# A change to a kernel

A Trainium2 kernel in raw Bass. Each change is traced through the code before it is run; then its result is given, and at the end why.

## The inputs

The reference program's inputs, by name, type and shape:

~~~text
x: float32 [8, 256, 1024]
itok_B_2_6: int32 [8]
L0_cond_W_gate: float32 [2752, 1024]
L0_cond_W_up: float32 [2752, 1024]
L0_cond_W_down: float32 [1024, 2752]
L0_cond_A_gate: float32 [1, 16, 16, 1024]
L0_cond_B_gate: float32 [1, 16, 2752, 16]
L0_cond_A_up: float32 [1, 16, 16, 1024]
L0_cond_B_up: float32 [1, 16, 2752, 16]
L0_cond_A_down: float32 [1, 16, 16, 2752]
L0_cond_B_down: float32 [1, 16, 1024, 16]
L0_ffn_gate_w: float32 [8, 1024]
L0_ffn_base_w: float32 [1024, 1024]
L0_ffn_base_b: float32 [1024]
L0_ffn_lora_A: float32 [8, 16, 1024]
L0_ffn_lora_B: float32 [8, 1024, 16]
~~~

## The kernel

This version passes the check below. Parts that the changes do not touch are left out, as marked.

~~~python
import concourse.bass as bass
import numpy as np
from concourse import mybir
from contextlib import ExitStack
P = 128
BATCH, SEQ, H = 8, 256, 1024
F = 2752
IDS, RANK = 16, 16
EXPERTS = 8
ER = EXPERTS * RANK
TOK = 512
CHUNKS = BATCH * SEQ // TOK
KT = H // P
FT = F // P
FREM = F - FT * P
# ... lines 16 to 22 stand in the diff
S_LOW = S_DOWN + 3 * KT
S_BASE = S_LOW + 1
SLABS = S_BASE + KT
RING = 3
# ... lines 27 to 38 stand in the diff
    with ctx:
        def sb(name, shape, dt):
            return ctx.enter_context(nc.sbuf_tensor(name, shape, dt))
        def sem(name):
            return ctx.enter_context(nc.semaphore(name))
        xs = sb("xs", [P, 2, KT, TOK], f32r)
        dn = sb("dn", [P, 2, KT, TOK], f32r)
        act = sb("act", [P, 2, FT, TOK], f32r)
        act_rem = sb("act_rem", [P, TOK], f32r)
        slab = sb("slab", [P, RING, 2 * SLAB], f32r)
        raw = sb("raw", [P, RING, SLAB], fp32)
        b_raw = sb("b_raw", [P, 1024], fp32)
        b_st = sb("b_st", [P, 1024], f32r)
        r_mv = sb("r_mv", [P, 2, TOK], f32r)
        phl = sb("phl", [P, 2, TOK], f32r)
        x_stage = sb("x_stage", [P, 2, TOK], fp32)
        res = sb("res", [P, 2, TOK], fp32)
        s_sb = sb("s_sb", [P, TOK], fp32)
        a_sb = sb("a_sb", [P, TOK], fp32)
        route = sb("route", [P, 4, EXPERTS, RANK], fp32)
# ... lines 59 to 70 stand in the diff
        mf = sb("mf", [P, 4, 8], fp32)
        eq = sb("eq", [P, 2, 4, 8], fp32)
        wt = sb("wt", [P, 5, 4], fp32)
        ids = sb("ids", [1, BATCH + 2], i32)
# ... lines 75 to 84 stand in the diff
        hi_done, slab_ready, slab_used = sem("hi_done"), sem("slab_ready"), sem("slab_used")
# ... lines 86 to 91 stand in the diff
        down_done, dn_hi, dn_ready = sem("down_done"), sem("dn_hi"), sem("dn_ready")
        gl_ready, low_ready, lg_done, gap_ready, exp_done = sem("gl_ready"), sem("low_ready"), sem("lg_done"), sem("gap_ready"), sem("exp_done")
        route_step, route_ready, wt_done = sem("route_step"), sem("route_ready"), sem("wt_done")
        wl_raw, wl_hi, wl_ready = sem("wl_raw"), sem("wl_hi"), sem("wl_ready")
        out_done, out_evac = sem("out_done"), sem("out_evac")
        res_full = [sem("res_full0"), sem("res_full1")]
        stored = [sem("stored0"), sem("stored1")]
        passed = {e: sem(f"passed_{e}") for e in ("pool", "dve", "sp")}
        block = ctx.enter_context(nc.Block())
        def is_low(s):
            return s % SLABS in (S_AGU, S_ADN)
        def arrivals(s):
            return sum(q % RING == s % RING and not is_low(q) for q in range(s + 1))
        ARRIVALS = [sum(q % RING == i and not is_low(q) for q in range(SLABS)) for i in range(RING)]
        def eight(t, n=P):
            return t.rearrange("p (k n) -> p k n", n=n)
        def plane(t, n):
# ... lines 109 to 122 stand in the diff
                sp.dma_start(raw[:, slot % RING], src).then_inc(raw_full[slot % RING], 16)
# ... lines 124 to 139 stand in the diff
                    sp.wait_ge(slab_ready, c * SLABS + (s - (RING - 1)))
# ... lines 141 to 147 stand in the diff
                    for b, a in enumerate(which):
                        sp.dma_start(b_raw[b * 64:(b + 1) * 64, 0:width], src(a)).then_inc(b_full, 16)
                def b_group(g):
                    return lambda a: b_gu[bass.ds(a, 1), :, bass.ds(g * (GROUP * 256) + 256, GROUP * 256)].rearrange("a p n -> (a p) n")
                load_b(None, lambda a: b_gu[bass.ds(a, 1), :, 0:256].rearrange("a p n -> (a p) n"), 256)
                slabs(2, 3)
                load_b(1, b_group(0), GROUP * 256)
# ... lines 155 to 165 left out
                with sp.Fori(0, KT // 2) as i:
                    for j in range(2):
                        sp.wait_ge(x_ready, c * KT + i * 2 + (KT + j - 1))
                        sp.dma_start(x_stage[:, j], x_t[bass.ds(c + 1, 1), bass.ds(i * 2 + j, 1)].rearrange("a b p n -> (a b p) n"))\
                            .then_inc(xst_full[j], 16)
                        slabs(3, 51 + 3 * j, i * 6)
                sp.wait_ge(b_ready, c * LB + (FT + 1 + KT))
# ... lines 173 to 188 stand in the diff
                    pool.sem_inc(passed["pool"], 1)
                def load_res(m):
                    pool.dma_start(res[:, m % 2], x_t[bass.ds(c, 1), m].rearrange("a p n -> (a p) n")).then_inc(res_full[m % 2], 16)
                def store(m):
                    pool.wait_ge(out_evac, c * KT + (m + 1))
                    pool.sem_inc(passed["pool"], 1)
                    pool.dma_start(out[bass.ds(c, 1), m].rearrange("a p n -> (a p) n"), res[:, m % 2]).then_inc(stored[m % 2], 16)
# ... lines 196 to 212 left out
        def agu_raw(i, b):
            return eight(raw[:, i, b * KT * 32:(b + 1) * KT * 32], 32)
        def adn(i, b, half):
            at = b * 32 + half * 16
            return eight(slab[:, i, 0:(FT + 1) * 64], 64)[:, :, at:at + 16]
        def adn_raw(i, b):
            return eight(raw[:, i, b * (FT + 1) * 16:(b + 1) * (FT + 1) * 16], 16)
        @block.scalar
# ... lines 221 to 234 stand in the diff
                if s >= RING:
                    ae.wait_ge(slab_used, c * SLABS + turn * per_turn + (s - (RING - 1)))
                if s % SLABS == S_AGU:
                    rnd(agu(i, 0, 0), agu_raw(i, 0))
                    last = rnd(agu(i, 1, 0), agu_raw(i, 1))
                elif s % SLABS == S_ADN:
                    rnd(adn(i, 0, 0), adn_raw(i, 0))
                    last = rnd(adn(i, 1, 0), adn_raw(i, 1))
                else:
                    last = rnd(slab[:, i, 0:SLAB], raw[:, i])
                last.then_inc(hi_done, 1)
            def x_high(k, stage, use):
                ae.wait_ge(xst_full[stage], use)
                rnd(tile(xs, 0, k), x_stage[:, stage]).then_inc(x_hi, 1)
# ... lines 249 to 263 stand in the diff
                for w in range(2):
                    for rows, toks in HALVES:
                        last = rnd(r_mv[rows, w, toks], ps_t[w][rows, toks])
# ... lines 267 to 276 stand in the diff
                    if not (last_group and k == GROUP - 1):
                        nxt = (k + 1) % GROUP
                        ae.wait_ge(b_full, c * (B_LOADS * 32) + g * 32 + 32 * (2 + (f0 + 1) // GROUP))
                        rnd(b_st[:, nxt * 256:(nxt + 1) * 256], b_raw[:, nxt * 256:(nxt + 1) * 256]).then_inc(b_hi, 1)
                    ae.wait_ge(gate_done, c * FT + g * GROUP + (f0 + 1))
                    ae.activation(s_sb[:], bank[2 * k][:], ACT.Silu).then_inc(silu_done, 1)
                    hi(c, 6 + 2 * f0, g, 6)
                    ae.wait_ge(gu_evac, c * GU_EVAC + g * GROUP + (f0 + 4))
                    rnd(tile(act, 0, f0 if last_group else g * GROUP + k), a_sb[:]).then_inc(act_hi, 1)
                with ae.Fori(0, GROUPS - 1) as g:
                    for k in range(GROUP):
# ... lines 288 to 295 stand in the diff
                for rows, toks in HALVES:
                    last = rnd(r_mv[rows, 0, toks], ps_td[rows, toks])
                last.then_inc(r_hi, 1)
                with ae.Fori(0, KT // 2) as i:
                    for j in range(2):
# ... lines 301 to 307 stand in the diff
                b_high(c, 0, 1024, B_LOADS)
                ae.wait_ge(slab_used, c * SLABS + (S_LOW + 1))
                ae.copy(gl_sb, ps_gl[0:2 * EXPERTS, :]).then_inc(gl_ready, 1)
                ae.copy(s_sb[:], ps_low[:]).then_inc(low_ready, 1)
                hi(c, 72)
                hi(c, 73)
                ae.wait_ge(gap_ready, c + 1)
                ae.activation(wt[:, 1], wt[:, 0], ACT.Exp).then_inc(exp_done, 1)
                hi(c, 74)
                hi(c, 75)
                ae.wait_ge(wl_raw, c + 1)
                rnd(phl[:, 0], a_sb[:]).then_inc(wl_hi, 1)
                for s in range(76, SLABS + RING):
                    hi(c, s)
                ae.wait_ge(out_done, c * KT + KT)
        @block.vector
# ... lines 324 to 340 stand in the diff
                if s % SLABS == S_AGU:
                    low_part(agu(i, 0, 1), agu_raw(i, 0), agu(i, 0, 0))
                    last = low_part(agu(i, 1, 1), agu_raw(i, 1), agu(i, 1, 0))
                elif s % SLABS == S_ADN:
                    low_part(adn(i, 0, 1), adn_raw(i, 0), adn(i, 0, 0))
                    last = low_part(adn(i, 1, 1), adn_raw(i, 1), adn(i, 1, 0))
                else:
                    last = low_part(slab[:, i, SLAB:], raw[:, i], slab[:, i, 0:SLAB])
                last.then_inc(slab_ready, 1)
            def x_low(k, stage, n):
                ve.wait_ge(x_hi, n)
                low_part(tile(xs, 1, k), x_stage[:, stage], tile(xs, 0, k)).then_inc(x_ready, 1)
            def b_rows(at, width, count, src):
                ve.wait_ge(b_hi, count)
                b = b_st[:, at:at + width]
                ve.scalar_tensor_tensor(b, b.bitcast(fp32), col[:, 1:2], b_raw[:, src], ALU.mult, ALU.add).then_inc(b_ready, 1)
# ... lines 357 to 387 stand in the diff
                    if not (last_group and k == GROUP - 1):
# ... lines 389 to 399 stand in the diff
                with ve.Fori(0, GROUPS - 1) as g:
                    for k in range(GROUP):
# ... lines 402 to 407 stand in the diff
                ve.wait_ge(r_hi, c * 2 + 2)
                halves = r_rows(0, ps_td)
                halves[0].then_inc(dn_ready, 1)
                halves[1].then_inc(r_ready, 1)
                with ve.Fori(0, KT // 2) as i:
                    for j in range(2):
# ... lines 414 to 418 left out
                        low_part(tile(dn, 1, i * 2 + j), bank[j][:], tile(dn, 0, i * 2 + j)).then_inc(dn_ready, 1)
                        lo(c, 50 + 3 * j, i, 6)
                ve.wait_ge(b_hi, c * LB + LB)
                low_part(r_mv[:].rearrange("p a n -> p (a n)"), b_raw[:], b_st[:]).then_inc(b_ready, 1)
# ... lines 423 to 432 left out
                for t in range(4):
                    last = ve.max(mx[:, t], lg[:, t])
                step(last)
                ve.tensor_tensor(wt[:, 0], mx[:, :, 1], mx[:, :, 0], ALU.subtract).then_inc(gap_ready, 1)
                for t in range(4):
# ... lines 438 to 444 stand in the diff
                ve.wait_ge(exp_done, c + 1)
                step(ve.tensor_scalar(wt[:, 2], wt[:, 1], 1.0, None, ALU.add))
                step(ve.reciprocal(wt[:, 4], wt[:, 2]))
                step(ve.tensor_scalar(wt[:, 3], wt[:, 4], 2.0, None, ALU.mult))
                step(ve.tensor_tensor(wt[:, 4], wt[:, 3], wt[:, 1], ALU.mult))
                for n in range(2):
                    last = ve.tensor_tensor(eq[:, n], eq[:, n], wt[:, 3 + n].rearrange("p (t a) -> p t a", a=1).to_broadcast([P, 4, EXPERTS]), ALU.mult)
# ... lines 452 to 454 left out
                ve.tensor_copy(route[:].rearrange("p t e r -> p (t e) r"), weights).then_inc(route_ready, 1)
# ... lines 456 to 459 left out
                ve.wait_ge(low_ready, c + 1)
                ve.tensor_tensor(a_sb[:], s_sb[:], ps_wt[:], ALU.mult).then_inc(wl_raw, 1)
                ve.wait_ge(wl_hi, c + 1)
                low_part(phl[:, 1], a_sb[:], phl[:, 0]).then_inc(wl_ready, 1)
                lo(c, 76)
# ... lines 465 to 471 stand in the diff
                lo(c, 77)
                evacuate(2)
                evacuate(3)
                lo(c, 78)
                evacuate(4)
# ... lines 477 to 482 left out
        def _(pe):
            def three(ps, w_hi, w_lo, m_hi, m_lo, start, stop=False):
                pe.matmul(ps, w_hi, m_hi, start=start, stop=False)
                pe.matmul(ps, w_hi, m_lo, start=False, stop=False)
                return pe.matmul(ps, w_lo, m_hi, start=False, stop=stop)
# ... lines 488 to 519 stand in the diff
                    for w, done in ((0, gate_done), (1, up_done)):
                        s = S_GATE + 2 * f0 + w
                        slab_is_ready(s, g, 6)
                        i = s % RING
                        ps = bank[2 * k + w][:]
# ... lines 525 to 530 stand in the diff
                with pe.Fori(0, GROUPS - 1) as g:
                    for k in range(GROUP):
# ... lines 533 to 538 stand in the diff
                for f in range(FT):
                    if f == FT - 1:
# ... lines 541 to 551 stand in the diff
                        for part in range(3):
                            s = S_DOWN + 3 * j + part
                            slab_is_ready(s, ii, 6)
                            i = s % RING
# ... lines 556 to 561 stand in the diff
                                last = pe.matmul(ps, slab_tile(i, 1, t), act_rem[:], start=False, stop=False)
                            last.then_inc(slab_used, 1)
# ... lines 564 to 570 stand in the diff
                    if k == KT - 1:
                        pe.wait_ge(dn_ready, c * DN + DN)
                    for half in range(2):
                        pe.matmul(ps_gl[0:2 * EXPERTS, :], gw[:, k], dn[:, half, k], start=(k + half == 0), stop=(k == KT - 1 and half == 1))
                    last = three(ps_low[:], slab_tile(i, 0, k), slab_tile(i, 1, k), dn[:, 0, k], dn[:, 1, k], k == 0, k == KT - 1)
                last.then_inc(slab_used, 1)
                def base(m):
# ... lines 578 to 602 stand in the diff
                pe.wait_ge(b_ready, c * LB + LB)
                for m in range(4):
                    experts(m)
                for m in range(4, KT):
                    base(m)
                    experts(m)
_OUT = (CHUNKS, KT, P, TOK)
def _layouts(x, itok, w_gate, w_up, w_down, a_gate, b_gate, a_up, b_up, a_down, b_down, gate_w, base_w, base_b, lora_a, lora_b):
    def stat(w):
        o, i = w.shape
        return w.reshape(o // P, P, i // P, P).transpose(0, 3, 2, 1)
    whole = FT * P
    gate, up = stat(w_gate[:whole]), stat(w_up[:whole])
    gu = np.stack([gate, up], 1).reshape(2 * FT, P, KT, P)
    rem = stat(np.concatenate([w_gate[whole:], w_up[whole:]]))
    down = np.zeros((H, 3 * SLAB), np.float32)
    down[:, :whole] = w_down[:, :whole]
    down[:, whole:whole + FREM] = down[:, whole + FREM:whole + 2 * FREM] = w_down[:, whole:]
    down = stat(down).reshape(KT, P, 3, KT, P).transpose(0, 2, 1, 3, 4).reshape(3 * KT, P, KT, P)
    low = stat(lora_a.reshape(ER, H))
    w_stream = np.concatenate([rem, gu, down, low, stat(base_w)]).reshape(-1, P, SLAB)
    def a_tiles(a):
        n, r, i = a.shape
        return a.reshape(n, r, i // P, P).transpose(0, 3, 2, 1)
    a_gu = np.concatenate([a_tiles(a_gate[0]), a_tiles(a_up[0])], 3).reshape(IDS, P, KT * 32)
    dnr = a_down[0][:, :, whole:]
    a_dn = a_tiles(np.concatenate([a_down[0][:, :, :whole], dnr, dnr], 2)).reshape(IDS, P, (FT + 1) * RANK)
    bg, bu, bd = (b[0].transpose(0, 2, 1) for b in (b_gate, b_up, b_down))
    b_gu = np.zeros((IDS, RANK, FT + 1, 2, P), np.float32)
    b_gu[:, :, 0, 0, :FREM], b_gu[:, :, 0, 1, FREM:] = bg[:, :, whole:], bu[:, :, whole:]
# ... lines 633 to 644 stand in the diff
def _constants():
    r = np.arange(P)
    batch, j, rank = r // 64, r // RANK % 4, r % RANK
    q_batch, q_which, q_rank = r // 64, r // RANK % 2, r % RANK
    same = (q_batch[:, None] == batch) & (q_rank[:, None] == rank)
    c_gu = np.concatenate([0.5 * (same & (q_which[:, None] == w)) for w in range(2)], 1)
    d = np.arange(64)
    c_dn = 0.5 * ((d // 32)[:, None] == batch) * ((d % RANK)[:, None] == rank)
    cols = np.stack([-(j % 2), -(j // 2)], 1)
# ... lines 654 to 661 stand in the diff
    from concourse.bass_utils import run_bass_kernel_spmd as _run
# ... lines 663 to 669 stand in the diff
    out = nc.dram_tensor("out_0", _OUT, _mybir.dt.float32, kind="ExternalOutput").ap()
    build(nc, **args, out=out)
    r = _run(nc, [{f"in_{k}": v for k, v in arrays.items()}], core_ids=[0])
    got = r.results[0]["out_0"]
    return got.transpose(0, 3, 1, 2).reshape(BATCH, SEQ, H)
~~~

## The check

Each version is built for the chip and then run in the instruction-level simulator with its race detector on. The run must end, and the outputs must be finite and agree with the reference within bounds. A version can fail by a data race, a semaphore race, a deadlock, NaN or inf, wrong values, a read of memory that it has not written, or a refusal by the build. The simulator fills memory that was never written with NaN and refuses most reads of bytes that still belong to an earlier tile.

## Change 1, to the kernel above

~~~diff
--- before.py
+++ after.py
@@ -16,7 +16,7 @@
 GROUP = 3
 GROUPS = FT // GROUP
 SLAB = KT * P
-S_AGU, S_REM = 0, 1
+S_REM, S_AGU = 0, 1
 S_GATE = 2
 S_ADN = S_GATE + 2 * FT
 S_DOWN = S_ADN + 1
@@ -27,12 +27,15 @@
 W_REM, W_GATE, W_DOWN = 0, 1, 1 + 2 * FT
 W_LOW = W_DOWN + 3 * KT
 W_BASE = W_LOW + 1
+C_GU, C_DN, C_GATE = 0, 2 * P, 3 * P
+K_COL, K_SUM, K_IOTA, K_BIAS = P, P + 2, P + 2 + EXPERTS, P + 2 + 2 * EXPERTS
+K_COLS = K_BIAS + KT
 LB = 1 + FT + KT + 1
 B_LOADS = 1 + GROUPS + 2
-GU_EVAC = FT + 3
+GU_EVAC = FT + 5
 DN = KT + 2
 ROUTE = 11
-def build(nc, w_stream, a_gu, a_dn, b_gu, b_dn, lora_b, gate_w, bias, x_t, idx, c_gu, c_dn, ident, cols, sum16, iota, out):
+def build(nc, w_stream, a_gu, a_dn, b_gu, b_dn, lora_b, to_split, kept, x_t, idx, out):
     fp32, f32r, i32, u32 = mybir.dt.float32, mybir.dt.float32r, mybir.dt.int32, mybir.dt.uint32
     ALU, ACT = mybir.AluOpType, mybir.ActivationFunctionType
     ctx = ExitStack()
@@ -59,12 +62,13 @@
         gl_sb = route[0:2 * EXPERTS].rearrange("p a e r -> p (a e r)")
         cgu = sb("cgu", [P, 2, P], f32r)
         cdn = sb("cdn", [64, P], f32r)
-        idn = sb("idn", [P, P], fp32)
+        kept_sb = sb("kept_sb", [P, K_COLS], fp32)
         gw = sb("gw", [P, KT, 2 * EXPERTS], f32r)
-        bias_sb = sb("bias_sb", [P, KT], fp32)
-        col = sb("col", [P, 2], fp32)
-        s16 = sb("s16", [2 * EXPERTS, EXPERTS], fp32)
-        io = sb("io", [P, EXPERTS], fp32)
+        idn = kept_sb[:, 0:P]
+        col = kept_sb[:, K_COL:K_COL + 2]
+        s16 = kept_sb[0:2 * EXPERTS, K_SUM:K_SUM + EXPERTS]
+        io = kept_sb[:, K_IOTA:K_IOTA + EXPERTS]
+        bias_sb = kept_sb[:, K_BIAS:K_BIAS + KT]
         lg = sb("lg", [P, 4, 8], fp32)
         mx = sb("mx", [P, 4, 8], fp32)
         mi = sb("mi", [P, 4, 8], u32)
@@ -75,10 +79,12 @@
         idc = sb("idc", [1, BATCH + 2], i32)
         idf = sb("idf", [1, 2, BATCH + 2], fp32)
         bank = [ctx.enter_context(nc.psum_tensor(f"bank{i}", [P, TOK], fp32)) for i in range(8)]
-        ps_p, ps_rem, ps_t = bank[2], bank[3], (bank[0], bank[1])
+        ps_p, ps_rem, ps_t = bank[2], bank[7], (bank[4], bank[5])
         ps_pd, ps_td = bank[6], bank[7]
         ps_low, ps_gl, ps_lg, ps_wt = bank[2], bank[3], bank[0], bank[1]
-        const_full = sem("const_full")
+        ps_out = [bank[4], bank[5], bank[6], bank[7], bank[2], bank[3], bank[4], bank[5]]
+        const_full, idx_full = sem("const_full"), sem("idx_full")
+        x0_full = [sem(f"x0_full{k}") for k in range(KT)]
         const_ready, const_hi, id_step = sem("const_ready"), sem("const_hi"), sem("id_step")
         raw_full = [sem(f"raw_full{i}") for i in range(RING)]
         low_full = sem("low_full")
@@ -86,6 +92,7 @@
         b_full, b_hi, b_ready = sem("b_full"), sem("b_hi"), sem("b_ready")
         xst_full = [sem("xst_full0"), sem("xst_full1")]
         x_hi, x_ready = sem("x_hi"), sem("x_ready")
+        p_done = sem("p_done")
         p_hi, p_ready, t_done, r_hi, r_ready = sem("p_hi"), sem("p_ready"), sem("t_done"), sem("r_hi"), sem("r_ready")
         rem_done, gate_done, up_done = sem("rem_done"), sem("gate_done"), sem("up_done")
         silu_done, gu_evac, act_hi, act_ready = sem("silu_done"), sem("gu_evac"), sem("act_hi"), sem("act_ready")
@@ -109,14 +116,13 @@
             return t[n] if isinstance(n, int) else t[bass.ds(n, 1)].rearrange("a p n -> (a p) n")
         def tile(t, half, n):
             return t[:, half, n] if isinstance(n, int) else t[:, half, bass.ds(n, 1)].rearrange("p a n -> p (a n)")
+        first_stage = [x_stage[:, 0], x_stage[:, 1], b_raw[:, 0:TOK], b_raw[:, TOK:2 * TOK], s_sb[:], a_sb[:],
+                       x_stage[:, 0], x_stage[:, 1]]
+        to_split_sb = res[:].rearrange("p a n -> p (a n)")
         HALVES = ((slice(0, 64), slice(0, TOK // 2)), (slice(64, P), slice(TOK // 2, TOK)))
         OTHERS = ((slice(0, 64), slice(TOK // 2, TOK)), (slice(64, P), slice(0, TOK // 2)))
         @block.sync
         def _(sp):
-            for dst, src in ((ids[:], idx), (raw[:, 0, 0:2 * P], c_gu), (raw[0:64, 0, 2 * P:3 * P], c_dn), (idn[:], ident),
-                             (col[:], cols), (s16[:], sum16), (io[:], iota), (bias_sb[:], bias),
-                             (raw[:, 0, 4 * P:4 * P + KT * EXPERTS], gate_w)):
-                sp.dma_start(dst, src).then_inc(const_full, 16)
             def adapters(c):
                 return [sp.value_load(idc[0:1, bass.ds(c * 2 + b, 1)], min_val=0, max_val=IDS - 1) for b in range(2)]
             def load_slab(slot, src):
@@ -124,16 +130,21 @@
             def load_low(slot, src, which, width):
                 for b, a in enumerate(which):
                     sp.dma_start(raw[:, slot % RING, b * width:(b + 1) * width], plane(src, a)).then_inc(low_full, 16)
-            sp.wait_ge(const_ready, 1)
-            first = adapters(0)
-            for k in range(2):
-                sp.dma_start(x_stage[:, k], x_t[0, k]).then_inc(xst_full[k], 16)
-            load_low(0, a_gu, first, KT * 32)
-            load_slab(1, w_stream[W_REM])
-            load_slab(2, w_stream[W_GATE])
-            for k in range(2, KT):
-                sp.wait_ge(x_ready, k - 1)
-                sp.dma_start(x_stage[:, k % 2], x_t[0, k]).then_inc(xst_full[k % 2], 16)
+            def first_x(k):
+                sp.dma_start(first_stage[k], x_t[0, k]).then_inc(x0_full[k], 16)
+            first_x(0)
+            load_slab(S_REM, w_stream[W_REM])
+            sp.dma_start(ids[:], idx).then_inc(idx_full, 16)
+            for k in range(1, 6):
+                first_x(k)
+            sp.dma_start(to_split_sb[:, 0:C_GATE + KT * EXPERTS], to_split).then_inc(const_full, 16)
+            sp.wait_ge(id_step, 4)
+            load_low(S_AGU, a_gu, adapters(0), KT * 32)
+            sp.dma_start(kept_sb[:], kept).then_inc(const_full, 16)
+            load_slab(S_GATE, w_stream[W_GATE])
+            for k in range(6, KT):
+                sp.wait_ge(x_ready, k - 5)
+                first_x(k)
             with sp.Fori(0, CHUNKS) as c:
                 which = adapters(c)
                 def slab_slot_free(s):
@@ -141,7 +152,7 @@
                 def slabs(count, s, turn=0):
                     for k in range(count):
                         slab_slot_free(turn + (s + k))
-                        load_slab(s + k, plane(w_stream, turn + (s + k - (S_REM if s < S_ADN else 2))))
+                        load_slab(s + k, plane(w_stream, turn + (s + k - (S_GATE - W_GATE if s < S_ADN else S_DOWN - W_DOWN))))
                 def load_b(after, src, width):
                     if after is not None:
                         sp.wait_ge(b_ready, c * LB + after)
@@ -173,16 +184,17 @@
                 for b in range(2):
                     sp.dma_start(b_raw[b * 64:(b + 1) * 64, :], lora_b[b * 64:(b + 1) * 64, :]).then_inc(b_full, 16)
                 slabs(3, 75)
-                slab_slot_free(SLABS)
-                load_low(SLABS, a_gu, adapters(c + 1), KT * 32)
-                slab_slot_free(SLABS + 1)
-                load_slab(SLABS + 1, w_stream[W_REM])
+                slab_slot_free(SLABS + S_REM)
+                load_slab(SLABS + S_REM, w_stream[W_REM])
+                slab_slot_free(SLABS + S_AGU)
+                load_low(SLABS + S_AGU, a_gu, adapters(c + 1), KT * 32)
                 sp.wait_ge(b_ready, c * LB + LB)
                 sp.sem_inc(passed["sp"], 1)
                 slab_slot_free(SLABS + 2)
                 load_slab(SLABS + 2, w_stream[W_GATE])
         @block.gpsimd
         def _(pool):
+            pool.wait_ge(const_ready, 1)
             with pool.Fori(0, CHUNKS) as c:
                 def stored_by(m):
                     pool.wait_ge(stored[m % 2], c * 64 + 16 * (m // 2))
@@ -221,14 +233,10 @@
         def _(ae):
             def rnd(dst, src):
                 return ae.activation(dst, src, ACT.Copy)
-            ae.wait_ge(const_full, 16 * 9)
-            rnd(cgu[:].rearrange("p a n -> p (a n)"), raw[:, 0, 0:2 * P])
-            rnd(cdn[:], raw[0:64, 0, 2 * P:3 * P])
-            rnd(gw[:, :, 0:EXPERTS], eight(raw[:, 0, 4 * P:4 * P + KT * EXPERTS], EXPERTS)).then_inc(const_hi, 1)
             def hi(c, s, turn=0, per_turn=0):
                 i = s % RING
                 if is_low(s):
-                    low = c * 64 + 32 * (1 + (s == S_ADN) + 2 * (s == SLABS))
+                    low = c * 64 + 32 * (1 + (s == S_ADN) + 2 * (s == SLABS + S_AGU))
                     ae.wait_ge(low_full, low)
                 else:
                     ae.wait_ge(raw_full[i], c * (16 * ARRIVALS[i]) + turn * (16 * per_turn // RING) + 16 * arrivals(s))
@@ -249,15 +257,24 @@
             def b_high(c, at, width, loads, src=0):
                 ae.wait_ge(b_full, c * (B_LOADS * 32) + loads * 32)
                 rnd(b_st[:, at:at + width], b_raw[:, src:src + width]).then_inc(b_hi, 1)
-            for k in range(2):
-                x_high(k, k, 16)
-            for s in range(RING):
-                hi(0, s)
-            for k in range(2, KT):
-                x_high(k, k % 2, 16 * (k // 2 + 1))
+            def first_x_high(k):
+                ae.wait_ge(x0_full[k], 16)
+                rnd(xs[:, 0, k], first_stage[k]).then_inc(x_hi, 1)
+            first_x_high(0)
+            hi(0, S_REM)
+            for k in range(1, 6):
+                first_x_high(k)
+            hi(0, S_AGU)
+            for k in range(6, KT):
+                first_x_high(k)
+            hi(0, S_GATE)
+            ae.wait_ge(const_full, 16 * 2)
+            rnd(cgu[:].rearrange("p a n -> p (a n)"), to_split_sb[:, C_GU:C_GU + 2 * P])
+            rnd(cdn[:], to_split_sb[0:64, C_DN:C_DN + P])
+            rnd(gw[:, :, 0:EXPERTS], eight(to_split_sb[:, C_GATE:C_GATE + KT * EXPERTS], EXPERTS)).then_inc(const_hi, 1)
             with ae.Fori(0, CHUNKS) as c:
                 b_high(c, 768, 256, 1)
-                ae.wait_ge(slab_used, c * SLABS + 1)
+                ae.wait_ge(p_done, c * 2 + 1)
                 rnd(phl[:, 0], ps_p[:]).then_inc(p_hi, 1)
                 hi(c, 3)
                 ae.wait_ge(t_done, c * 2 + 1)
@@ -267,10 +284,6 @@
                 last.then_inc(r_hi, 1)
                 hi(c, 4)
                 b_high(c, 0, 256, 2)
-                ae.wait_ge(rem_done, c + 1)
-                ae.activation(s_sb[0:64, :], ps_rem[0:64, :], ACT.Silu).then_inc(silu_done, 1)
-                ae.wait_ge(gu_evac, c * GU_EVAC + 2)
-                rnd(act_rem[0:64, :], a_sb[0:64, :]).then_inc(act_hi, 1)
                 def gu_tile(g, k, last_group):
                     f0 = (GROUPS - 1) * GROUP + k if last_group else k
                     hi(c, 5 + 2 * f0, g, 6)
@@ -288,8 +301,12 @@
                         gu_tile(g, k, False)
                 for k in range(GROUP):
                     gu_tile(0, k, True)
+                ae.wait_ge(rem_done, c + 1)
+                ae.activation(s_sb[0:64, :], ps_rem[0:64, :], ACT.Silu).then_inc(silu_done, 1)
+                ae.wait_ge(gu_evac, c * GU_EVAC + GU_EVAC - 1)
+                rnd(act_rem[0:64, :], a_sb[0:64, :]).then_inc(act_hi, 1)
                 ae.wait_ge(b_full, c * (B_LOADS * 32) + 32 * (B_LOADS - 1))
-                ae.wait_ge(slab_used, c * SLABS + (S_ADN + 1))
+                ae.wait_ge(p_done, c * 2 + 2)
                 rnd(phl[0:64, 0], ps_pd[0:64, :]).then_inc(p_hi, 1)
                 hi(c, 47)
                 ae.wait_ge(t_done, c * 2 + 2)
@@ -301,7 +318,7 @@
                         hi(c, 48 + 3 * j, i, 6)
                         rnd(b_st[:, j * P:(j + 1) * P], b_raw[:, bass.ds(i * 256 + j * P, P)]).then_inc(b_hi, 1)
                         hi(c, 49 + 3 * j, i, 6)
-                        x_high(i * 2 + j, j, c * 64 + i * 16 + 80)
+                        x_high(i * 2 + j, j, c * 64 + i * 16 + 16)
                         ae.wait_ge(down_done, c * KT + i * 2 + (j + 1))
                         rnd(tile(dn, 0, i * 2 + j), bank[j][:]).then_inc(dn_hi, 1)
                         hi(c, 50 + 3 * j, i, 6)
@@ -324,17 +341,14 @@
         def _(ve):
             def low_part(dst, src, high, scale=None):
                 return ve.tensor_tensor(dst, src, high.bitcast(fp32), ALU.subtract)
-            ve.wait_ge(const_full, 16 * 9)
+            ve.wait_ge(idx_full, 16)
             ve.tensor_copy(idf[:, 0], ids[:]).then_inc(id_step, 1)
             ve.wait_ge(id_step, 1)
             ve.tensor_scalar(idf[:, 1], idf[:, 0], 0.0, float(IDS), ALU.is_lt, ALU.mult).then_inc(id_step, 1)
             ve.wait_ge(id_step, 2)
             ve.tensor_tensor(idf[:, 0], idf[:, 0], idf[:, 1], ALU.add).then_inc(id_step, 1)
             ve.wait_ge(id_step, 3)
-            ve.tensor_scalar(idc[:], idf[:, 0], 0.0, float(IDS - 1), ALU.max, ALU.min)
-            ve.wait_ge(const_hi, 1)
-            low_part(gw[:, :, EXPERTS:], eight(raw[:, 0, 4 * P:4 * P + KT * EXPERTS], EXPERTS), gw[:, :, 0:EXPERTS])\
-                .then_inc(const_ready, 1)
+            ve.tensor_scalar(idc[:], idf[:, 0], 0.0, float(IDS - 1), ALU.max, ALU.min).then_inc(id_step, 1)
             def lo(c, s, turn=0, per_turn=0):
                 i = s % RING
                 ve.wait_ge(hi_done, c * SLABS + turn * per_turn + (s + 1))
@@ -357,31 +371,34 @@
             def r_rows(w, ps):
                 return [ve.scalar_tensor_tensor(r_mv[rows, w, toks], r_mv[rows, w, toks].bitcast(fp32), col[rows, 0:1],
                                                 ps[rows, toks], ALU.mult, ALU.add) for rows, toks in HALVES]
-            x_low(0, 0, 1)
-            x_low(1, 1, 2)
-            for s in range(RING):
-                lo(0, s)
-            for k in range(2, KT):
-                x_low(k, k % 2, k + 1)
+            def first_x_low(k):
+                ve.wait_ge(x_hi, k + 1)
+                low_part(xs[:, 1, k], first_stage[k], xs[:, 0, k]).then_inc(x_ready, 1)
+            first_x_low(0)
+            lo(0, S_REM)
+            for k in range(1, 6):
+                first_x_low(k)
+            lo(0, S_AGU)
+            for k in range(6, KT):
+                first_x_low(k)
+            lo(0, S_GATE)
+            ve.wait_ge(const_full, 16 * 2)
+            ve.wait_ge(const_hi, 1)
+            low_part(gw[:, :, EXPERTS:], eight(to_split_sb[:, C_GATE:C_GATE + KT * EXPERTS], EXPERTS), gw[:, :, 0:EXPERTS])\
+                .then_inc(const_ready, 1)
             with ve.Fori(0, CHUNKS) as c:
-                for rows, toks in OTHERS:
-                    cleared = ve.memset(r_mv[rows, :, toks].bitcast(fp32), 0.0)
-                cleared.then_inc(dn_ready, 1)
+                for (rows, toks), count in zip(OTHERS, (gu_evac, dn_ready)):
+                    ve.memset(r_mv[rows, :, toks].bitcast(fp32), 0.0).then_inc(count, 1)
                 b_rows(768, 256, c * LB + 1, slice(0, 256))
                 ve.wait_ge(p_hi, c * 2 + 1)
                 low_part(phl[:, 1], ps_p[:], phl[:, 0]).then_inc(p_ready, 1)
                 lo(c, 3)
                 ve.wait_ge(r_hi, c * 2 + 1)
-                r_rows(0, ps_t[0])
-                halves = r_rows(1, ps_t[1])
-                halves[0].then_inc(gu_evac, 1)
-                halves[1].then_inc(r_ready, 1)
+                for half in r_rows(0, ps_t[0]):
+                    half.then_inc(gu_evac, 1)
+                r_rows(1, ps_t[1])[1].then_inc(r_ready, 1)
                 lo(c, 4)
                 b_rows(0, 256, c * LB + 2, slice(0, 256))
-                ve.wait_ge(silu_done, c * (FT + 1) + 1)
-                ve.tensor_tensor(a_sb[0:64, :], s_sb[0:64, :], ps_rem[64:P, :], ALU.mult).then_inc(gu_evac, 1)
-                ve.wait_ge(act_hi, c * (FT + 1) + 1)
-                low_part(act_rem[64:P, :], a_sb[0:64, :], act_rem[0:64, :]).then_inc(gu_evac, 1)
                 def gu_tile(g, k, last_group):
                     f0 = (GROUPS - 1) * GROUP + k if last_group else k
                     lo(c, 5 + 2 * f0, g, 6)
@@ -389,11 +406,10 @@
                         nxt = (k + 1) % GROUP
                         b_rows(nxt * 256, 256, c * LB + g * GROUP + (f0 + 3), slice(nxt * 256, nxt * 256 + 256))
                     ve.wait_ge(up_done, c * FT + g * GROUP + (f0 + 1))
-                    ve.wait_ge(silu_done, c * (FT + 1) + g * GROUP + (f0 + 2))
-                    ve.wait_ge(gu_evac, c * GU_EVAC + g * GROUP + (f0 + 3))
+                    ve.wait_ge(silu_done, c * (FT + 1) + g * GROUP + (f0 + 1))
                     ve.tensor_tensor(a_sb[:], s_sb[:], bank[2 * k + 1][:], ALU.mult).then_inc(gu_evac, 1)
                     lo(c, 6 + 2 * f0, g, 6)
-                    ve.wait_ge(act_hi, c * (FT + 1) + g * GROUP + (f0 + 2))
+                    ve.wait_ge(act_hi, c * (FT + 1) + g * GROUP + (f0 + 1))
                     f = f0 if last_group else g * GROUP + k
                     low_part(tile(act, 1, f), a_sb[:], tile(act, 0, f)).then_inc(act_ready, 1)
                     ve.wait_ge(act_ready, c * FT + g * GROUP + (f0 + 1))
@@ -402,6 +418,11 @@
                         gu_tile(g, k, False)
                 for k in range(GROUP):
                     gu_tile(0, k, True)
+                ve.wait_ge(silu_done, c * (FT + 1) + (FT + 1))
+                ve.tensor_tensor(a_sb[0:64, :], s_sb[0:64, :], ps_rem[64:P, :], ALU.mult).then_inc(gu_evac, 1)
+                ve.wait_ge(act_hi, c * (FT + 1) + (FT + 1))
+                low_part(act_rem[64:P, :], a_sb[0:64, :], act_rem[0:64, :]).then_inc(gu_evac, 1)
+                ve.wait_ge(gu_evac, c * GU_EVAC + GU_EVAC)
                 ve.wait_ge(p_hi, c * 2 + 2)
                 low_part(phl[0:64, 1], ps_pd[0:64, :], phl[0:64, 0]).then_inc(p_ready, 1)
                 lo(c, 47)
@@ -438,7 +459,7 @@
                     last = ve.max_index(mi[:, t], mx[:, t], lg[:, t])
                 step(last)
                 step(ve.tensor_copy(mf[:], mi[:]))
-                experts = io[:].rearrange("p (a e) -> p a e", a=1).to_broadcast([P, 4, EXPERTS])
+                experts = io.rearrange("p (a e) -> p a e", a=1).to_broadcast([P, 4, EXPERTS])
                 for n in range(2):
                     last = ve.tensor_tensor(eq[:, n], experts, mf[:, :, n:n + 1].to_broadcast([P, 4, EXPERTS]), ALU.is_equal)
                 step(last)
@@ -465,7 +486,7 @@
                 def evacuate(m):
                     ve.wait_ge(out_done, c * KT + (m + 1))
                     ve.wait_ge(res_full[m % 2], c * 64 + 16 * (m // 2 + 1))
-                    ve.scalar_tensor_tensor(res[:, m % 2], bank[4 + m % 4][:], bias_sb[:, m:m + 1], res[:, m % 2],
+                    ve.scalar_tensor_tensor(res[:, m % 2], ps_out[m][:], bias_sb[:, m:m + 1], res[:, m % 2],
                                             ALU.add, ALU.add).then_inc(out_evac, 1)
                 evacuate(0)
                 evacuate(1)
@@ -488,32 +509,30 @@
             def slab_tile(i, half, k):
                 at = half * SLAB + k * P
                 return slab[:, i, at:at + P]
-            pe.wait_ge(const_ready, 1)
             with pe.Fori(0, CHUNKS) as c:
                 def slab_is_ready(s, turn=0, per_turn=0):
                     pe.wait_ge(slab_ready, c * SLABS + turn * per_turn + (s + 1))
-                pe.wait_ge(x_ready, c * KT + KT)
+                def remainder(tiles):
+                    for k in tiles:
+                        pe.wait_ge(x_ready, c * KT + (k + 1))
+                        last = three(ps_rem[:], slab_tile(S_REM, 0, k), slab_tile(S_REM, 1, k), xs[:, 0, k], xs[:, 1, k], k == 0)
+                    return last
+                slab_is_ready(S_REM)
+                remainder(range(0, KT // 2))
                 slab_is_ready(S_AGU)
                 for k in range(KT):
+                    pe.wait_ge(x_ready, c * KT + (k + 1))
                     for half in range(2):
                         last = pe.matmul(ps_p[:], slab[:, S_AGU % RING, k * P:(k + 1) * P], xs[:, half, k],
                                          start=(k + half == 0), stop=(k == KT - 1 and half == 1))
-                last.then_inc(slab_used, 1)
-                slab_is_ready(S_REM)
-                i = S_REM % RING
-                for k in range(KT):
-                    last = three(ps_rem[:], slab_tile(i, 0, k), slab_tile(i, 1, k), xs[:, 0, k], xs[:, 1, k], k == 0)
-                    if k == 5:
-                        pe.wait_ge(p_ready, c * 2 + 1)
-                        for w in range(2):
-                            pe.matmul(ps_t[w][:], cgu[:, w], phl[:, 0], start=True, stop=False)
-                            fold = pe.matmul(ps_t[w][:], cgu[:, w], phl[:, 1], start=False, stop=True)
-                        fold.then_inc(t_done, 1)
-                last.then_inc(slab_used, 1)
-                pe.wait_ge(r_ready, c * 2 + 1)
-                pe.wait_ge(b_ready, c * LB + 1)
-                pe.matmul(ps_rem[:], b_st[:, 768:896], r_mv[:, 0], start=False, stop=False)
-                pe.matmul(ps_rem[:], b_st[:, 896:1024], r_mv[:, 1], start=False, stop=True).then_inc(rem_done, 1)
+                last.then_inc(p_done, 1)
+                remainder(range(KT // 2, KT)).then_inc(slab_used, 1)
+                pe.wait_ge(const_hi, 1)
+                pe.wait_ge(p_ready, c * 2 + 1)
+                pe.matmul(ps_t[0][:], cgu[:, 0], phl[:, 0], start=True, stop=False).then_inc(slab_used, 1)
+                pe.matmul(ps_t[0][:], cgu[:, 0], phl[:, 1], start=False, stop=True)
+                pe.matmul(ps_t[1][:], cgu[:, 1], phl[:, 0], start=True, stop=False)
+                pe.matmul(ps_t[1][:], cgu[:, 1], phl[:, 1], start=False, stop=True).then_inc(t_done, 1)
                 def gu_tile(g, k, last_group):
                     f0 = (GROUPS - 1) * GROUP + k if last_group else k
                     pe.wait_ge(gu_evac, c * GU_EVAC + g * GROUP + (f0 + 1))
@@ -525,6 +544,7 @@
                         for t in range(KT):
                             last = three(ps, slab_tile(i, 0, t), slab_tile(i, 1, t), xs[:, 0, t], xs[:, 1, t], t == 0)
                         last.then_inc(slab_used, 1)
+                        pe.wait_ge(r_ready, c * 2 + 1)
                         if w == 0:
                             pe.wait_ge(b_ready, c * LB + g * GROUP + (f0 + 2))
                         pe.matmul(ps, b_st[:, k * 256 + w * P:k * 256 + (w + 1) * P], r_mv[:, w], start=False, stop=True).then_inc(done, 1)
@@ -533,6 +553,8 @@
                         gu_tile(g, k, False)
                 for k in range(GROUP):
                     gu_tile(0, k, True)
+                pe.matmul(ps_rem[:], b_st[:, 768:896], r_mv[:, 0], start=False, stop=False)
+                pe.matmul(ps_rem[:], b_st[:, 896:1024], r_mv[:, 1], start=False, stop=True).then_inc(rem_done, 1)
                 slab_is_ready(S_ADN)
                 i = S_ADN % RING
                 pe.wait_ge(act_ready, c * FT + (FT - 1))
@@ -541,11 +563,9 @@
                         pe.wait_ge(act_ready, c * FT + FT)
                     for half in range(2):
                         pe.matmul(ps_pd[0:64, :], slab[:, i, f * 64:(f + 1) * 64], act[:, half, f], start=(f + half == 0), stop=False)
-                pe.matmul(ps_pd[0:64, :], slab[:, i, FT * 64:(FT + 1) * 64], act_rem[:], start=False, stop=True).then_inc(slab_used, 1)
-                pe.wait_ge(p_ready, c * 2 + 2)
-                pe.matmul(ps_td[:], cdn[:], phl[0:64, 0], start=True, stop=False)
-                pe.matmul(ps_td[:], cdn[:], phl[0:64, 1], start=False, stop=True).then_inc(t_done, 1)
-                with pe.Fori(0, KT // 2) as ii:
+                pe.wait_ge(gu_evac, c * GU_EVAC + GU_EVAC)
+                pe.matmul(ps_pd[0:64, :], slab[:, i, FT * 64:(FT + 1) * 64], act_rem[:], start=False, stop=True).then_inc(p_done, 1)
+                def down_pair(ii, first):
                     for j in range(2):
                         pe.wait_ge(dn_ready, c * DN + ii * 2 + (j + 1))
                         ps = bank[j][:]
@@ -556,6 +576,10 @@
                             for t in range(min(KT, FT - part * KT)):
                                 f = part * KT + t
                                 last = three(ps, slab_tile(i, 0, t), slab_tile(i, 1, t), act[:, 0, f], act[:, 1, f], f == 0)
+                                if first and j == 0 and f == KT - 2:
+                                    pe.wait_ge(p_ready, c * 2 + 2)
+                                    pe.matmul(ps_td[:], cdn[:], phl[0:64, 0], start=True, stop=False).then_inc(slab_used, 1)
+                                    pe.matmul(ps_td[:], cdn[:], phl[0:64, 1], start=False, stop=True).then_inc(t_done, 1)
                             if part == 2:
                                 t += 1
                                 pe.matmul(ps, slab_tile(i, 0, t), act_rem[:], start=False, stop=False)
@@ -564,7 +588,11 @@
                         pe.wait_ge(r_ready, c * 2 + 2)
                         pe.wait_ge(b_ready, c * LB + ii * 2 + (FT + 2 + j))
                         pe.matmul(ps, b_st[:, j * P:(j + 1) * P], r_mv[:, 0], start=False, stop=True).then_inc(down_done, 1)
+                down_pair(0, True)
+                with pe.Fori(1, KT // 2) as ii:
+                    down_pair(ii, False)
                 slab_is_ready(S_LOW)
+                pe.wait_ge(const_ready, 1)
                 i = S_LOW % RING
                 pe.wait_ge(dn_ready, c * DN + (DN - 1))
                 for k in range(KT):
@@ -578,25 +606,25 @@
                     s = S_BASE + m
                     slab_is_ready(s)
                     i = s % RING
-                    if m >= 4:
-                        pe.wait_ge(out_evac, c * KT + (m - 3))
+                    if m >= 6:
+                        pe.wait_ge(out_evac, c * KT + (m - 5))
                     for k in range(KT):
-                        last = three(bank[4 + m % 4][:], slab_tile(i, 0, k), slab_tile(i, 1, k), dn[:, 0, k], dn[:, 1, k], k == 0)
+                        last = three(ps_out[m][:], slab_tile(i, 0, k), slab_tile(i, 1, k), dn[:, 0, k], dn[:, 1, k], k == 0)
                     last.then_inc(slab_used, 1)
                 lora_lo = r_mv[:].rearrange("p a n -> p (a n)")
                 def experts(m):
                     cols_m = slice(m * P, (m + 1) * P)
-                    three(bank[4 + m % 4][:], b_st[:, cols_m], lora_lo[:, cols_m], phl[:, 0], phl[:, 1], False, True).then_inc(out_done, 1)
+                    three(ps_out[m][:], b_st[:, cols_m], lora_lo[:, cols_m], phl[:, 0], phl[:, 1], False, True).then_inc(out_done, 1)
                 base(0)
                 pe.wait_ge(gl_ready, c + 1)
                 for t in range(4):
-                    last = pe.matmul(ps_lg[:, t * 8:(t + 1) * 8], gl_sb[:, t * P:(t + 1) * P], s16[:], start=True, stop=True)
+                    last = pe.matmul(ps_lg[:, t * 8:(t + 1) * 8], gl_sb[:, t * P:(t + 1) * P], s16, start=True, stop=True)
                 last.then_inc(lg_done, 1)
                 base(1)
                 base(2)
                 pe.wait_ge(route_ready, c + 1)
                 for t in range(4):
-                    last = pe.matmul(ps_wt[:, t * P:(t + 1) * P], route[:, t].rearrange("p e r -> p (e r)"), idn[:], start=True, stop=True)
+                    last = pe.matmul(ps_wt[:, t * P:(t + 1) * P], route[:, t].rearrange("p e r -> p (e r)"), idn, start=True, stop=True)
                 last.then_inc(wt_done, 1)
                 base(3)
                 pe.wait_ge(wl_ready, c + 1)
@@ -633,12 +661,13 @@
     b_gu[:, :, 1:, 0], b_gu[:, :, 1:, 1] = bg[:, :, :whole].reshape(IDS, RANK, FT, P), bu[:, :, :whole].reshape(IDS, RANK, FT, P)
     b_gu = np.tile(b_gu.reshape(IDS, RANK, -1), (1, 4, 1))
     b_dn = np.tile(bd, (1, 4, 1))
+    c_gu, c_dn, kept = _constants()
     x_t = x.reshape(CHUNKS, TOK, KT, P).transpose(0, 2, 3, 1)
     return {
         "w_stream": w_stream, "a_gu": a_gu, "a_dn": a_dn, "b_gu": b_gu, "b_dn": b_dn,
         "lora_b": lora_b.transpose(0, 2, 1).reshape(ER, H),
-        "gate_w": gate_w.reshape(EXPERTS, KT, P).transpose(2, 1, 0).reshape(P, KT * EXPERTS),
-        "bias": base_b.reshape(KT, P).T,
+        "to_split": np.concatenate([c_gu, c_dn, gate_w.reshape(EXPERTS, KT, P).transpose(2, 1, 0).reshape(P, KT * EXPERTS)], 1),
+        "kept": np.concatenate([kept, base_b.reshape(KT, P).T], 1),
         "x_t": np.concatenate([x_t, x_t[:1]]),
         "idx": np.concatenate([itok, itok[:2]]).reshape(1, BATCH + 2),
     }
@@ -654,8 +683,10 @@
     e = np.arange(EXPERTS)
     sum16 = (np.arange(2 * EXPERTS) % EXPERTS)[:, None] == e
     iota = np.broadcast_to(e, (P, EXPERTS))
-    made = {"c_gu": c_gu, "c_dn": c_dn, "ident": np.eye(P), "cols": cols, "sum16": sum16, "iota": iota}
-    return {k: v.astype(np.float32) for k, v in made.items()}
+    kept = np.zeros((P, K_BIAS))
+    kept[:, :P], kept[:, K_COL:K_COL + 2], kept[:2 * EXPERTS, K_SUM:K_SUM + EXPERTS], kept[:, K_IOTA:K_IOTA + EXPERTS] = np.eye(P), cols, sum16, iota
+    c_dn = np.concatenate([c_dn, np.zeros_like(c_dn)])
+    return [v.astype(np.float32) for v in (c_gu, c_dn, kept)]
 def kernel(**inputs):
     import concourse.bacc as _bacc
     from concourse import mybir as _mybir
@@ -663,7 +694,7 @@
     names = ["x", "itok_B_2_6", "L0_cond_W_gate", "L0_cond_W_up", "L0_cond_W_down", "L0_cond_A_gate", "L0_cond_B_gate",
              "L0_cond_A_up", "L0_cond_B_up", "L0_cond_A_down", "L0_cond_B_down", "L0_ffn_gate_w", "L0_ffn_base_w",
              "L0_ffn_base_b", "L0_ffn_lora_A", "L0_ffn_lora_B"]
-    arrays = _layouts(*(np.asarray(inputs[n]) for n in names)) | _constants()
+    arrays = _layouts(*(np.asarray(inputs[n]) for n in names))
     arrays = {k: np.ascontiguousarray(v) for k, v in arrays.items()}
     nc = _bacc.Bacc("TRN2", target_bir_lowering=False, num_devices=1, dynamic_dma_scratch_size=2048)
     args = {k: nc.dram_tensor(f"in_{k}", v.shape, _mybir.dt.from_np(v.dtype), kind="ExternalInput").ap() for k, v in arrays.items()}
~~~

### Trace

1. The diff in order.
- `S_REM, S_AGU = 0, 1`: slab slots 0 and 1 swap. `GU_EVAC` goes from FT + 3 to FT + 5.
- Constants are packed into `to_split` (staged in `res`) and `kept_sb`.
- `ps_rem` moves to bank 7, `ps_t` to banks 4 and 5, and `ps_out` is a new bank list. `idx_full`, `x0_full[k]` and `p_done` are new.
- `first_stage` places the first x tiles in `x_stage`, `b_raw`, `s_sb` and `a_sb`.
- SP: new prologue, slab offset, and tail order of REM and AGU. Pool: `wait_ge(const_ready, 1)`.
- ACT: new prologue, remainder after the gate/up tiles, `p_done` waits, `xst_full` count less 64.
- DVE: `idc` gets `id_step` 4, new prologue, memsets count on `gu_evac` and `dn_ready`, remainder moved, `evacuate` uses `ps_out`.
- PE: remainder split around AGU, the remainder's fold deferred, `down_pair` peeled, `out_evac` waits changed.
- Host: packed arrays.

2. Constants: FT = 21, FREM = 64, S_GATE = 2, S_ADN = 44, S_DOWN = 45, S_LOW = 69, S_BASE = 70, SLABS = 78. The plane offset is `S_GATE - W_GATE` = 1, so slab 3 loads plane 2. For S_DOWN the offset is 45 - 43 = 2. Both equal the old values.

3. Does `gu_evac` add up? Per chunk: one memset, two halves of `r_rows(0)`, 21 tiles, two remainder instructions, total 26 = FT + 5. ACT waits f + 4 for tile f, which is 3 + f + 1. PE waits f + 1: tile 3 waits 4, the evacuation of tile 0. The ACT remainder waits 25, the `a_sb` write. `dn_ready` gets 1 + 1 + 8 = 10 = DN. The counts agree.

4. Are the early gate/up banks free? Tile 1 (banks 2, 3) follows PE's `p_ready` wait, so `ps_p` has been read. Tile 2 (banks 4, 5) waits `gu_evac` 3, both reads of `ps_t[0]`, and tile 0 already waited `r_ready`, which comes from the last read of `ps_t[1]`. Bank 7 is held for the remainder and no gate/up tile touches it.

5. Across chunks, bank 7 was `ps_out[3]`. PE begins with `slab_is_ready(S_REM)`, at least (c+1)*78 + 1. That increment comes from `lo(c, 78)`, placed after `evacuate(3)` on DVE; the Trainium skill calls the VectorE queue strict FIFO. Bank 2, `ps_out[4]`, is evacuated before the AGU slab's `lo`, slot 79. Banks 4 and 5 wait for `p_ready`, later than every evacuation.

6. Inside the output phase, `base(4)` takes bank 2 (`ps_low`) after `wl_ready`, which follows `low_ready`. `base(5)` takes bank 3, read before `gl_ready`. `base(6)` waits `out_evac` 1 for bank 4, and `base(7)` waits 2 for bank 5. No conflict appears.

7. Can the delayed `slab_used` increments deadlock? ACT's `hi(c, 47)` needs 47 - 2 = 45 uses. The 45th comes from the first `ps_td` matmul at f = 6 of slab 45. PE there waits `p_ready`, which DVE raises after `p_hi`, and ACT issues `p_hi` before `hi(c, 47)`. Slab 45 is ready from the last gate/up tiles. No cycle. At the start, REM gives 1 and the first `ps_t[0]` matmul gives 2; `hi(c, 3)` needs 1 and `hi(c, 4)` needs 2.

8. Constants: `to_split` is 256 + 128 + 64 = 448 columns inside 1024 of `res`. ACT and DVE wait `const_full` 32, the full total of two DMAs, before using it or `kept_sb`. Pool waits `const_ready` before loading `res`. PE waits `const_hi` before `cgu`. `idc` is complete at `id_step` 4, which SP awaits. `low_full` totals are 32, 64 and 96 per chunk as `hi` expects.

9. Stage reuse, `x_stage`: `first_x(6)` waits `x_ready` 1 and `first_x(7)` waits 2, so tiles 0 and 1 have been consumed before `x_stage` is refilled. `s_sb` and `a_sb` are next written by ACT's SiLU and DVE's multiply, after PE's matmuls that needed `x_ready` 8. These close.

10. Stage reuse, `b_raw`: tiles 2 and 3 stand in `b_raw[:, 0:TOK]` and `b_raw[:, TOK:2 * TOK]`. ACT reads tile 2 in `rnd(xs[:, 0, k], first_stage[k])`, then DVE reads it in `low_part(xs[:, 1, k], first_stage[k], xs[:, 0, k])`, raising `x_ready` to 3. Who writes `b_raw` next? SP, in chunk 0: `load_b(None, ..., 256)` sends two DMAs, `b_raw[b * 64:(b + 1) * 64, 0:width]`, columns 0 to 255 of all partitions. Does a wait precede them?

11. SP's waits before that point are `id_step` 4, `x_ready` 1 and `x_ready` 2. Inside the loop come `adapters(c)` (register loads from `idc`) and function definitions. `load_b` waits on `b_ready` only under `if after is not None`, and here it is None. `slabs(2, 3)` with its `slab_ready` waits comes afterwards. So SP holds at most `x_ready` 2, which proves tiles 0 and 1 only. ACT's and DVE's reads of tile 2 are unordered with the new write. The old prologue never staged in `b_raw`, and for chunk 1 on, SP's `b_ready` LB wait in the previous trip covers the load.

12. The first DMA into tile 2's stage is not known complete to SP either: `x0_full[2]` is awaited by ACT only. The Trainium skill (DMA page) says two DMAs are not ordered even on one queue, and only the completion semaphore orders them. Hence write against write is also unordered on `b_raw[:, 0:256]`. Later `load_b(1, ...)` waits for `b_ready` 1, which DVE raises after its whole prologue, so tile 3's region closes.

13. Weighing: counts, banks and slab order all close. The open access is chunk 0's first `b_raw` load over staged x tile 2. No printed wait orders it on any schedule, so the race detector should report it; wrong x values would only be the consequence when timing is unlucky. The forecast is a data race on `b_raw`.

Verdict before the run: it fails with a data race (chance of passing: 8 in 100).

### Result

The version failed with a data race.

~~~text
RaceCondition: Single-core race (core 0)
WRITE(b_raw) without proper synchronization with prior op READ(b_raw) which is DVE instruction #8, but this WRITE is only synchronized with DVE instructions through #7. The current op is SDMA packets on HWDGE queue of SP (qSPDynamicHW) engines 0,1,2,3,4,5,6,7,8,9,10,11,12,13,14,15 (#15 on engine 0).
Prior Instruction I-1160 : DVE TensorTensor wait:S[x_hi]>=3 out=[dt.float32r@xs_set+5120:[[8192, 128], [1, 512]]] in=[dt.float32@b_raw_set:[[1024, 128], [1, 512]], dt.float32@xs_set+1024:[[8192, 128], [1, 512]]] op=AluOpType.subtract  update:S[x_ready]++1
Current Instruction I-135 :  SP DMACopy out=[dt.float32@b_raw_set:[[1024, 64], [1, 256]], R64[SP_bcreg0_lo:SP_bcreg0_hi]] in=[dt.float32@in_b_gu_set:R[SP_tmp_133][[5632, 64], [1, 256]], R64[SP_bcreg0_lo:SP_bcreg0_hi]] queue=qSPDynamicHW mode=Copy oob_is_err=True cce_op=AluOpType.bypass single_packet=False ant_dge_precooked=False  update:S[b_full]+=16
~~~

## Trying a fix

Steps 10 to 12 found it: SP's I-135, the first `load_b` into `b_raw`, is ordered only through DVE #7, while DVE #8 (I-1160, awaiting `x_hi` 3) still reads x tile 2 there. SP must hold `x_ready` 3 once, before the loop; later chunks are covered.

~~~diff
--- before.py
+++ after.py
@@ -146,4 +146,5 @@
                 sp.wait_ge(x_ready, k - 5)
                 first_x(k)
+            sp.wait_ge(x_ready, 3)
             with sp.Fori(0, CHUNKS) as c:
                 which = adapters(c)
~~~

`x_ready` 3 follows DVE's read of tile 2, which waited for ACT's read and, through it, for `x0_full[2]`; all three accesses now precede the load. Tile 3 stays covered by `b_ready` 1. The wait needs only x tiles and the REM slab that SP issued earlier, so no cycle arises, and later increments come from DVE in order. The remaining risk is a second fault in the large change that the early stop hid. Chance of passing: 85 in 100.

The patched version passed the check.

The check confirms that `x_ready` 3 closes the race, and it found no second fault; the patched version was not run on a chip. The patch cures the fault. It gives up only the overlap of SP's first loop loads (the `b_raw` load, and slab 3 behind it) with DVE's work on tile 2, and staging stays. The forecast's "needs only x tiles and the REM slab" is false: DVE's prologue first waits for `idx_full`, whose load SP also issued earlier.

## Why change 1 failed

A write to a staging buffer must be ordered after every earlier read of the data staged there; the rule comes from the message and the code. Before change 1 the first x tiles stood in `x_stage` only, so the first `b_raw` load of chunk 0 had nothing to overwrite. The fault can matter on a chip, because the Trainium skill's architecture page calls unsynced concurrent access to the same memory a real hazard. The failing version was not run on a chip.

The trace in hindsight. The forecast was right, and by the true cause; steps 10 and 11 decided it and hold. Step 12's write against write on `b_raw[:, 0:256]` is a real second gap that the message does not name. The patched version closes it too, since `x_ready` 3 implies that ACT had awaited `x0_full[2]`. The passing run supports the closures of steps 3 to 9 in the simulator. Step 5 rests on the printed DVE order for bank 7; for bank 2 it leans on the left-out lines after `evacuate(4)`.

To carry over. When a prologue starts borrowing a loop buffer as staging, find the loop's first write to each borrowed part of that buffer and check that it is ordered after every access to the borrowed data, especially where that first load carries no wait of its own.
